# A change to a kernel

A Trainium2 kernel in raw Bass. Each change is traced through the code before it is run; then its result is given, and at the end why.

## The inputs

The reference program's inputs, by name, type and shape:

~~~text
x: float32 [16, 256, 512]
ctx_2048: float32 [16, 256, 512]
mask_Bx1x2048_fk1: float32 [16, 1, 512]
L0_attn_w_q: float32 [512, 2048]
L0_attn_w_kv: float32 [512, 1024]
L0_attn_w_dense: float32 [2048, 512]
L0_xattn_Wq: float32 [256, 256]
L0_xattn_bq: float32 [256]
L0_xattn_Wk: float32 [256, 256]
L0_xattn_bk: float32 [256]
L0_xattn_Wv: float32 [256, 256]
L0_xattn_bv: float32 [256]
L0_ffn_Wg: float32 [8, 512]
L0_ffn_W1: float32 [8, 256, 512]
L0_ffn_W2: float32 [8, 512, 256]
L0_ffn_W3: float32 [8, 256, 512]
L0_ffn_bias: float32 [8]
~~~

## The kernel

This version passes the check below. Parts that the changes do not touch are left out, as marked.

~~~python
from contextlib import ExitStack
import concourse.bass as bass
from concourse import mybir
F32 = mybir.dt.float32
F32R = mybir.dt.float32r
BF16 = mybir.dt.bfloat16
I32 = mybir.dt.int32
ACT = mybir.ActivationFunctionType
ALU = mybir.AluOpType
AX = mybir.AxisListType
P = 128
BANK = 512
LN_EPS = 1e-5
# ... lines 14 to 17 left out
    eng.wait_ge(sem, value)
def attention_phase(nc, x_rows, w_q, w_kv, w_dense, xT_pairs, x1_rows, TOKENS, HIDDEN, SEQ, HEADS, GROUPS):
    D = P
    HALVES = 2
    G = GROUPS // HALVES
    HPG = HEADS // GROUPS
    NH = G * HPG
    TB = BANK // P
    KT = HIDDEN // P
    PAIRS = TOKENS // BANK
    UNITS = 2 * NH
    SCALE = float(D) ** -0.5
    FILLS = 16
    assert SEQ == 2 * P and FILLS == KT + G + TB // 2 + NH
    QW, KVW = NH * D, 2 * G * D
    XT_STEPS = {UNITS - 2: (0, 2), UNITS - 1: (2, KT)}
    NEG = -1.0e30
    with ExitStack() as ctx:
        def sb(name, shape, dt=F32):
            return ctx.enter_context(nc.sbuf_tensor(name, shape, dt))
        def psum(name, shape):
            return ctx.enter_context(nc.psum_tensor(name, shape, F32))
        def sem(name):
            return ctx.enter_context(nc.semaphore("a_" + name))
        def split_weights(name, shape):
            high = sb(name + "_h", shape, F32R)
            with nc.sbuf_tensor(name + "_raw", shape, F32) as raw:
                pass
            return [high, sb(name + "_l", shape, F32R)], raw
        wq, wq_raw = split_weights("wq", [P, KT, QW])
        wkv, wkv_raw = split_weights("wkv", [P, KT, KVW])
        wd, wd_raw = split_weights("wd", [P, NH, HIDDEN])
        x_in = sb("x_in", [P, TB, HIDDEN])
# ... lines 51 to 57 stand in the diff
        pT = [sb(f"pT_{s}", [P, 4, 3 * P], F32R) for s in "hl"]
        cT = [sb(f"cT_{s}", [P, G, HPG, BANK], F32R) for s in "hl"]
        ident = sb("ident", [P, P])
        ident_b = sb("ident_b", [P, P], BF16)
        causal = sb("causal", [P, P], BF16)
        stats = sb("stats", [P, TB, 6])
# ... lines 64 to 69 stand in the diff
        ps_proj = [psum(f"ps_proj{i}", [P, BANK]) for i in range(2)]
        ps_s = [psum(f"ps_s{i}", [P, BANK]) for i in range(2)]
        ps_pT = [psum(f"ps_pT{i}", [P, BANK]) for i in range(2)]
        ps_c = psum("ps_c", [P, BANK])
        ps_d = psum("ps_d", [P, BANK])
        consts = sem("consts")
        w_loaded = [sem(f"w_loaded{n}") for n in range(6)]
        w_high = sem("w_high")
        w_low = sem("w_low")
        x_loaded = sem("x_loaded")
        acc_loaded = sem("acc_loaded")
        stored = sem("stored")
        stats_done = sem("stats_done")
        aggr_done = sem("aggr_done")
        veps_done = sem("veps_done")
        rstd_done = sem("rstd_done")
        xn_done = sem("xn_done")
        xT_stored = sem("xT_stored")
        xT_loaded = sem("xT_loaded")
        proj_filled = sem("proj_filled")
# ... lines 90 to 95 stand in the diff
        probs_done_first = sem("probs_done_first")
        probs_done = sem("probs_done")
        pT_filled = sem("pT_filled")
        pT_high = sem("pT_high")
        pT_low = sem("pT_low")
        c_filled = sem("c_filled")
        c_high = sem("c_high")
        c_low = sem("c_low")
        d_filled = sem("d_filled")
        d_added = sem("d_added")
        def dense_bank(g, n):
            return ps_c if g == G - 1 and n % 2 else ps_d
        def unit(u):
            return 2 * (u // 4) + u % 2, u // 2 % 2
        def heads_context(c, n):
            m, b = unit(2 * n)
            return c[:, m // HPG, m % HPG:m % HPG + 2, b * SEQ:(b + 1) * SEQ]
        def given(kind, half):
            return kind == "turn" or half == 1 and kind != "last"
        def made(kind, half):
            return kind == "plain" and half == 0
        def tokens(rows, pair):
            return rows[pair].rearrange("(n p) h -> p n h", p=P)
        def chunks(half):
            out = []
            for part in range(2):
                at = (slice(None), slice(None), slice(part * G * D, (part + 1) * G * D))
                c0 = (part * GROUPS + half * G) * D
                out.append((wkv[0][at], wkv[1][at], wkv_raw[at],
                            w_kv[:, c0:c0 + G * D].rearrange("(k p) e -> p k e", p=P)))
            for part in range(2):
                k0, k1 = part * KT // 2, (part + 1) * KT // 2
                at = (slice(None), slice(k0, k1), slice(None))
                out.append((wq[0][at], wq[1][at], wq_raw[at],
                            w_q[k0 * P:k1 * P, half * QW:(half + 1) * QW].rearrange("(k p) e -> p k e", p=P)))
            for part in range(2):
                h0, h1 = part * NH // 2, (part + 1) * NH // 2
                at = (slice(None), slice(h0, h1), slice(None))
# ... lines 134 to 151 left out
        with nc.Block() as block:
# ... lines 153 to 174 left out
                        sp.wait_ge(proj_filled, FILLS * t + KT + G + 2)
                        load_weights(1, KV)
                    wait_alone(sp, stored, 16 * (t + 1), (consts, 6))
                    rows = x_rows if half == 0 else x1_rows
                    sp.dma_start(acc[:], tokens(rows, t - half * PAIRS)).then_inc(acc_loaded, 16)
                    if kind == "turn":
                        sp.wait_ge(xT_stored, 32 * PAIRS)
                    if given(kind, half):
                        wait_alone(sp, proj_filled, FILLS * (t + 1), (consts, 6))
                        for i in range(2):
                            sp.dma_start(xT[i][:].bitcast(F32), xT_pairs[t + 1 - PAIRS, i]).then_inc(xT_loaded, 16)
                    if kind == "turn":
                        load_weights(1, QUERY)
                    if kind != "last":
                        wait_alone(sp, d_added, G * TB * (t + 1) + 1, (consts, 6))
                        sp.dma_start(tokens(x1_rows, t - half * PAIRS), acc[:]).then_inc(stored, 16)
                    else:
                        for n in range(TB):
                            sp.wait_ge(d_added, TB * (G * t + G - 1) + n + 1 + 1)
                            sp.dma_start(tokens(x1_rows, t - half * PAIRS)[:, n, :], acc[:, n, :]).then_inc(stored, 16)
                pairs(body)(sp)
                sp.wait_ge(stored, 16 * (HALVES * PAIRS + TB))
            @block.gpsimd
            def _(pool):
                nc.gpsimd.memset(ident[:], 0.0).then_inc(consts, 1)
                nc.gpsimd.memset(causal[:], 0.0).then_inc(consts, 1)
                nc.gpsimd.memset(minus_half[:], -0.5).then_inc(consts, 1)
                pool.wait_ge(consts, 3)
                nc.gpsimd.affine_select(out=ident[:], in_=ident[:], compare_op=ALU.not_equal, fill=1.0, base=0,
                                        pattern=[[-1, P]], channel_multiplier=1).then_inc(consts, 1)
                nc.gpsimd.affine_select(out=causal[:], in_=causal[:], compare_op=ALU.is_ge, fill=NEG, base=0,
                                        pattern=[[-1, P]], channel_multiplier=1).then_inc(consts, 1)
                pool.wait_ge(consts, 5)
                nc.gpsimd.tensor_copy(ident_b[:], ident[:]).then_inc(consts, 1)
                def norm_scale(t):
                    wait_alone(pool, aggr_done, TB * (t + 1), (consts, 6))
                    nc.gpsimd.tensor_scalar(veps[:], mv[:, :, 1], LN_EPS, None, ALU.add).then_inc(veps_done, 1)
                    pool.wait_ge(veps_done, t + 1)
                    nc.gpsimd.tensor_tensor(veps[:], veps[:], minus_half[:], ALU.pow).then_inc(rstd_done, 1)
                norm_scale(0)
                def body(t, kind, half):
                    for u in range(UNITS):
                        s = u % 2
                        wait_alone(pool, rinv_done, UNITS * t + u + 1, (consts, 6))
                        nc.gpsimd.tensor_scalar(probs[:, s, P:3 * P], probs[:, s, P:3 * P], rinv[:, s, 1:2], None,
                                                ALU.mult).then_inc(probs_done, 1)
                        if u == TB + 3 and made(kind, half):
                            norm_scale(t + 1)
                pairs(body)(pool)
            @block.scalar
            def _(act):
                def inputs_high(t):
                    for j in range(KT):
                        act.wait_ge(proj_filled, FILLS * t + j + 1)
                        nc.scalar.activation(xT[0][:, j, :], ps_proj[j % 2][:], ACT.Copy).then_inc(proj_high, 1)
                def keys_high(t):
                    for g in range(G):
                        act.wait_ge(proj_filled, FILLS * t + KT + g + 1)
                        nc.scalar.activation(kT[0][:, g, :], ps_proj[g % 2][:], ACT.Copy).then_inc(proj_high, 1)
                def values(t, n):
                    act.wait_ge(proj_filled, FILLS * t + KT + G + n + 1)
                    nc.scalar.activation(v[0][:, 2 * n:2 * n + 2, :], ps_proj[n % 2][:], ACT.Copy).then_inc(proj_high, 1)
                def query(t, m):
                    act.wait_ge(proj_filled, FILLS * t + 8 + m + 1)
                    nc.scalar.activation(qT[0][:, m % 4, :], ps_proj[m % 2][:], ACT.Copy, scale=SCALE).then_inc(proj_high, 1)
# ... lines 240 to 249 stand in the diff
                def context(t, n):
                    act.wait_ge(c_filled, NH * t + n + 1)
                    nc.scalar.activation(heads_context(cT[0], n), ps_c[:].rearrange("p (h q) -> p h q", h=2),
                                         ACT.Copy).then_inc(c_high, 1)
                def weights_high(half, n):
                    high, _low, raw, _src = chunks(half)[n]
                    act.wait_ge(w_loaded[n], 16 * (half + 1))
                    nc.scalar.activation(high, raw, ACT.Copy).then_inc(w_high, 1)
                for n in KV:
                    weights_high(0, n)
                inputs_high(0)
                for n in QUERY:
                    weights_high(0, n)
                keys_high(0)
                for n in range(2):
                    weights_high(0, DENSE[n])
# ... lines 266 to 276 stand in the diff
                        if u % 2 == 1 and u >= 3:
                            context(t, (u - 3) // 2)
                        if u >= 1:
                            probs_transposed(t, u - 1)
                        if u == UNITS - 1 and given(kind, half):
                            act.wait_ge(proj_filled, FILLS * (t + 1) + KT)
                            act.sem_inc(proj_high, KT)
                        if u in XT_STEPS and made(kind, half):
                            if u == UNITS - 2:
                                act.wait_ge(xT_stored, 32 * (t + 1))
                            for j in range(*XT_STEPS[u]):
                                act.wait_ge(proj_filled, FILLS * (t + 1) + j + 1)
                                nc.scalar.activation(xT[0][:, j, :], ps_proj[j % 2][:], ACT.Copy).then_inc(proj_high, 1)
                        if kind == "turn" and u in SPLIT_AT_TURN[0]:
                            weights_high(1, SPLIT_AT_TURN[0][u])
                        if kind == "fresh" and u in SPLIT_AT_FRESH[0]:
                            weights_high(1, SPLIT_AT_FRESH[0][u])
                    probs_transposed(t, UNITS - 1)
                    if kind == "turn":
                        weights_high(1, QUERY[1])
                    if not last:
                        for g in range(G):
                            act.wait_ge(proj_filled, FILLS * (t + 1) + KT + g + 1)
                            nc.scalar.activation(kT[0][:, g, :], ps_proj[g % 2][:], ACT.Copy).then_inc(proj_high, 1)
                    context(t, NH - 1)
                    if not last:
                        for n in range(2):
# ... lines 304 to 309 stand in the diff
            def _(dve):
                def low(dst, ps, h):
                    return nc.vector.tensor_tensor(dst, ps, h.bitcast(F32), ALU.subtract)
                def row_stats(t, n):
                    if n == 0:
                        dve.wait_ge(x_loaded, 16 * (t + 1))
                    nc.vector.bn_stats(stats[:, n, :], x_in[:, n, :]).then_inc(stats_done, 1)
                def mean_and_variance(t):
                    wait_alone(dve, stats_done, TB * (t + 1), (consts, 6))
                    for n in range(TB):
                        nc.vector.bn_aggr(mv[:, n, :], stats[:, n, :]).then_inc(aggr_done, 1)
                def apply_norm(t, n):
                    if n == 0:
                        dve.wait_ge(rstd_done, t + 1)
                    nc.vector.tensor_scalar(xn[:, n, :], x_in[:, n, :], mv[:, n, 0:1], veps[:, n:n + 1],
                                            ALU.subtract, ALU.mult).then_inc(xn_done, 1)
                def xT_low(t, j0=0, j1=KT):
                    for j in range(j0, j1):
                        dve.wait_ge(proj_high, FILLS * t + j + 1)
                        low(xT[1][:, j, :], ps_proj[j % 2][:], xT[0][:, j, :]).then_inc(proj_low, 1)
                def k_low(t):
                    for g in range(G):
                        dve.wait_ge(proj_high, FILLS * t + KT + g + 1)
                        low(kT[1][:, g, :], ps_proj[g % 2][:], kT[0][:, g, :]).then_inc(proj_low, 1)
                def v_low(t, n):
                    dve.wait_ge(proj_high, FILLS * t + KT + G + n + 1)
                    src = v[0][:, 2 * n:2 * n + 2, :].rearrange("p a b -> p (a b)")
                    dst = v[1][:, 2 * n:2 * n + 2, :].rearrange("p a b -> p (a b)")
                    low(dst, ps_proj[n % 2][:], src).then_inc(proj_low, 1)
                def q_low(t, m):
                    dve.wait_ge(proj_high, FILLS * t + 8 + m + 1)
                    nc.vector.scalar_tensor_tensor(qT[1][:, m % 4, :], ps_proj[m % 2][:], SCALE,
                                                   qT[0][:, m % 4, :].bitcast(F32), ALU.mult,
                                                   ALU.subtract).then_inc(proj_low, 1)
# ... lines 344 to 351 stand in the diff
                    dve.wait_ge(exp_done, UNITS * t + u + 1)
                    nc.vector.reciprocal(rinv[:, s, :], rowsum[:, s, :]).then_inc(rinv_done, 1)
                    dve.wait_ge(rinv_done, UNITS * t + u + 1)
                    nc.vector.tensor_scalar(probs[:, s, 0:P], probs[:, s, 0:P], rinv[:, s, 0:1], None,
                                            ALU.mult).then_inc(probs_done_first, 1)
                def pT_low_part(t, u):
                    dve.wait_ge(pT_high, UNITS * t + u + 1)
                    low(pT[1][:, u % 4, :], ps_pT[u % 2][:, 0:3 * P], pT[0][:, u % 4, :]).then_inc(pT_low, 1)
                def c_low_part(t, n):
                    dve.wait_ge(c_high, NH * t + n + 1)
                    low(heads_context(cT[1], n), ps_c[:].rearrange("p (h q) -> p h q", h=2),
                        heads_context(cT[0], n)).then_inc(c_low, 1)
                def add_dense(t, g, n):
                    if g == 0 and n == 0:
                        dve.wait_ge(acc_loaded, 16 * (t + 1))
                    dve.wait_ge(d_filled, TB * (G * t + g) + n + 1)
                    nc.vector.tensor_tensor(acc[:, n, :], dense_bank(g, n)[:], acc[:, n, :], ALU.add).then_inc(d_added, 1)
                dve.sem_inc(c_low, 1)
                dve.sem_inc(d_added, 1)
                def weights_low(half, n):
                    high, low_part, raw, _src = chunks(half)[n]
                    dve.wait_ge(w_high, half * NCH + n + 1)
                    nc.vector.tensor_tensor(low_part, raw, high.bitcast(F32), ALU.subtract).then_inc(w_low, 1)
                for n in range(TB):
                    row_stats(0, n)
                mean_and_variance(0)
                for n in range(TB):
                    apply_norm(0, n)
                for n in KV:
                    weights_low(0, n)
                xT_low(0)
                for n in QUERY:
                    weights_low(0, n)
# ... lines 385 to 447 left out
            def _(pe):
                def product3(out, w, w_at, m, m_at, first=True, last=True):
                    for a, b, st, en in ((0, 0, first, False), (0, 1, False, False), (1, 0, False, last)):
                        ins = nc.tensor.matmul(out, w[a][w_at], m[b][m_at], start=st, stop=en)
                    return ins
# ... lines 453 to 459 left out
                    for j in range(j0, j1):
                        bank_free(FILLS * t + j)
                        for n in range(TB):
                            ins = nc.tensor.transpose(ps_proj[j % 2][:, n * P:(n + 1) * P], xn[:, n, j * P:(j + 1) * P], ident[:])
                        ins.then_inc(proj_filled, 1)
                def k_fill(t, g):
                    if g == 0:
                        pe.wait_ge(proj_low, FILLS * t + KT)
                    bank_free(FILLS * t + KT + g)
                    for kt in range(KT):
                        ins = product3(ps_proj[g % 2][:], wkv, (slice(None), kt, slice(g * D, (g + 1) * D)),
                                       xT, (slice(None), kt, slice(None)), kt == 0, kt == KT - 1)
                    ins.then_inc(proj_filled, 1)
                def v_fill(t, n):
                    bank_free(FILLS * t + KT + G + n)
                    for i in range(2):
                        blk = 2 * n + i
                        for kt in range(KT):
                            ins = product3(ps_proj[n % 2][:, i * G * D:(i + 1) * G * D],
                                           xT, (slice(None), kt, slice(blk * P, (blk + 1) * P)),
                                           wkv, (slice(None), kt, slice(G * D, 2 * G * D)), kt == 0, kt == KT - 1)
                    ins.then_inc(proj_filled, 1)
                def q_fill(t, m, part):
                    if part == 0:
                        bank_free(FILLS * t + 8 + m)
                    for kt in range(part * KT // 2, (part + 1) * KT // 2):
                        ins = product3(ps_proj[m % 2][:], wq, (slice(None), kt, slice(m * D, (m + 1) * D)),
                                       xT, (slice(None), kt, slice(None)), kt == 0, kt == KT - 1)
                    if part == 1:
                        ins.then_inc(proj_filled, 1)
                def scores(t, u):
                    m, b = unit(u)
# ... lines 492 to 503 stand in the diff
                    for m in range(2):
                        for part in range(2):
                            q_fill(t, m, part)
                    scores(t, 0)
                def transposes(t, u):
                    s = u % 2
                    pe.wait_ge(probs_done_first, UNITS * t + u + 1)
                    pe.wait_ge(probs_done, UNITS * t + u + 1)
                    for j in range(3):
                        ins = nc.tensor.transpose(ps_pT[s][:, j * P:(j + 1) * P], probs[:, s, j * P:(j + 1) * P], ident[:])
                    ins.then_inc(pT_filled, 1)
                def values_product(t, n):
                    m, b = unit(2 * n)
                    g, s = m // HPG, 2 * n % 4
                    pe.wait_ge(pT_low, UNITS * t + 2 * n + 2)
                    pe.wait_ge(c_low, NH * t + n + 1)
                    if n == 0:
                        pe.wait_ge(d_added, TB * G * t + 1)
                    vs = slice(g * D, (g + 1) * D)
                    c = ps_c[:].rearrange("p (h q) -> p h q", h=2)
                    product3(c, v, (slice(None), 2 * b, vs),
                             pT, (slice(None), slice(s, s + 2), slice(0, 2 * P)), True, False)
                    ins = product3(c[:, :, P:2 * P], v, (slice(None), 2 * b + 1, vs),
                                   pT, (slice(None), slice(s, s + 2), slice(2 * P, 3 * P)), False, True)
                    ins.then_inc(c_filled, 1)
                def dense(t, g, n):
                    if n == 0:
                        pe.wait_ge(c_low, NH * t + (g + 1) * HPG + 1)
                    if g < G - 1:
                        pe.wait_ge(d_added, TB * (G * t + g) + n + 1)
                    elif n == 0:
                        pe.wait_ge(d_added, TB * (G * t + g) + 1)
                    elif n >= 2:
                        pe.wait_ge(d_added, TB * (G * t + g) + n - 1 + 1)
                    for j in range(HPG):
                        ins = product3(dense_bank(g, n)[:], cT, (slice(None), g, j, slice(n * P, (n + 1) * P)),
                                       wd, (slice(None), g * HPG + j, slice(None)), j == 0, j == HPG - 1)
# ... lines 541 to 593 left out
def cross_attention_phase(nc, x1_seq, context_seq, mask, mask_cols, w_qT, b_q, w_kT, b_k, w_vT, b_v, aux_dram, rinv_dram, x2_seq, route, size):
    B, C, T = x1_seq.shape
# ... lines 596 to 598 left out
    CT = C // P
    TBL = T // P
# ... lines 601 to 606 left out
    UNITS = 2 * TBL
# ... lines 608 to 611 left out
    assert T == BANK and DH == 16 and QUADS == 4 and CT == 2 and TBL == 4
    with ExitStack() as ctx:
        def sb(name, shape, dt=F32):
            return ctx.enter_context(nc.sbuf_tensor("b_" + name, shape, dt))
        def psum(name, shape):
            return ctx.enter_context(nc.psum_tensor("b_" + name, shape, F32))
        def sem(name):
            return ctx.enter_context(nc.semaphore("b_" + name))
        stack = sb("stack", [P, QUADS, 2, 2, T], F32R)
        probs = sb("probs", [P, 2, 2, 2, T])
        v_stack = sb("v_stack", [P, TBL, C // DH, 32])
        v_raw = sb("v_raw", [P, TBL, C])
        w = {n: [sb(f"w{n}_{s}", [P, CT, C], F32R) for s in "hl"] for n in "qkv"}
        w_stage = sb("w_stage", [P, 3, CT, C])
        bias = {n: sb(f"bias_{n}", [P, 2]) for n in "qk"}
# ... lines 627 to 630 left out
        xs = [sb(f"x_{s}", [P, CT, T], F32R) for s in "hl"]
        cs = [sb(f"c_{s}", [P, CT, T], F32R) for s in "hl"]
# ... lines 633 to 637 left out
        mask_rows, one_minus, neg_row = (probs[0:B, 0, i // 2, i % 2, :] for i in range(3))
        max_rows = probs[0:B, 1].rearrange("b p i t -> b (p i) t").rearrange("b (r s) t -> b r s t", r=2)
        stats = sb("stats", [P, CT, 6])
        mv = sb("mv", [P, CT, 2])
        rstd = sb("rstd", [P, CT])
        shift = sb("shift", [P, CT])
        minus_half = sb("minus_half", [P, CT])
        ident = sb("ident", [P, P])
        negmax = sb("negmax", [P, TBL, 2, 2])
# ... lines 647 to 656 left out
        ps_s = [psum(f"ps_s{i}", [P, 2, BANK]) for i in range(3)]
        ps_p = psum("ps_p", [P, BANK])
        ps_o = psum("ps_o", [P, BANK])
# ... lines 660 to 709 left out
        PIECES = {(0, 1): ("k1", 1), (0, 2): ("q0", 1), (0, 3): ("q1", 1), (2, 1): ("v0", 1), (2, 2): ("v1", 1),
                  (3, 3): ("k0", 2)}
        TILES = ["k0", "k1", "q0", "q1"]
# ... lines 713 to 790 left out
        def spread(q, i):
            return slice(SIDE * i + q, SIDE * (i + 1), QUADS)
# ... lines 793 to 799 left out
        def load_bias(eng, n, src):
            with nc.allow_non_contiguous_dma(reason="a small vector"):
                heads = src.rearrange("(u d p i) h -> h u i d p", u=2, d=DH, p=2, i=2)
                for q in range(QUADS):
                    for i in range(2):
                        eng.dma_start(bias[n][spread(q, i), :], heads[q // 2, q % 2, i]).then_inc(bias_loaded[n], 16)
        W_AT = {"k": 0, "q": 1, "v": 2}
        W_PARTS = {"k": 1, "q": 2, "v": 3}
        FIRST_BANKS = {"k0": ps_p[:], "k1": ps_s[0][:, 0, :], "q0": ps_s[0][:, 1, :], "q1": ps_s[1][:, 0, :],
                       "v0": ps_s[1][:, 1, :], "v1": ps_s[2][:, 0, :]}
# ... lines 810 to 813 left out
        free, then_free, last_free = ps_s[FREE], *(ps_s[i] for i in SLOTS["last"][-2:])
        x_banks = [free[:, 0, :], free[:, 1, :], then_free[:, 0, :], then_free[:, 1, :]]
        route_sync, route_gpsimd, route_scalar, route_vector, route_tensor = route(ctx, (x_banks, ps_p[:], (ps_o[:], last_free[:, 0, :]), last_free[:, 1, :]))
        with nc.Block() as block:
# ... lines 818 to 965 left out
            def _(pool):
                route_constants, route_shifts, route_send = route_gpsimd(pool)
                nc.gpsimd.memset(ident[:], 0.0).then_inc(consts, 1)
                nc.gpsimd.memset(minus_half[:], -0.5).then_inc(consts, 1)
# ... lines 970 to 974 left out
                def norm_scale(b):
                    wait_alone(pool, aggr_done, CT * (b + 1), (consts, 5))
                    nc.gpsimd.tensor_scalar(rstd[:], mv[:, :, 1], LN_EPS, None, ALU.add).then_inc(norm_step, 1)
                    pool.wait_ge(norm_step, 3 * b + 1)
                    nc.gpsimd.tensor_tensor(rstd[:], rstd[:], minus_half[:], ALU.pow).then_inc(norm_step, 1)
                    pool.wait_ge(norm_step, 3 * b + 2)
                    nc.gpsimd.tensor_tensor(shift[:], mv[:, :, 0], rstd[:], ALU.mult).then_inc(norm_step, 1)
# ... lines 982 to 1011 left out
                def residual(b, g, q):
# ... lines 1013 to 1019 left out
                    nc.gpsimd.tensor_tensor(y[:, q, :], r_b[:, q, :], x_res[:, q, :], ALU.add).then_inc(y_done, 1)
# ... lines 1021 to 1092 left out
            def _(act):
                route_load, apply, copy_rows, copy_logits, exponentials, route_weights_high, route_finish = route_scalar(act)
                load_bias(act, "k", b_k)
                def weight_high(name):
                    act.wait_ge(w_loaded[name], 16)
                    if name == "v":
                        nc.scalar.activation(w["v"][0][:], w_stage[:, W_AT["v"], :, :], ACT.Copy).then_inc(w_high, 1)
                        return
                    for k in range(CT):
                        for p in range(2):
                            ins = nc.scalar.activation(
                                w[name][0][:, k, p * P:(p + 1) * P].rearrange("c (i d q) -> c q i d", q=QUADS, i=2),
                                head_cols(w_stage[:, W_AT[name], k, :], p), ACT.Copy)
                    ins.then_inc(w_high, 1)
                def context_high(b):
# ... lines 1108 to 1110 left out
                    nc.scalar.activation(cs[0][:], c_in[:], ACT.Copy).then_inc(cs_high, 1)
# ... lines 1112 to 1114 left out
                def normalised_part(b, k):
# ... lines 1116 to 1119 left out
                    nc.scalar.activation(xn[:, k, :], x_in[:, k, :], ACT.Identity, bias=shift[:, k:k + 1],
                                         scale=rstd[:, k:k + 1]).then_inc(xn_done, 1)
                def x_high(b):
                    act.wait_ge(xn_done, CT * (b + 1))
                    nc.scalar.activation(xs[0][:], xn[:], ACT.Copy).then_inc(xs_high, 1)
                def tile_high_part(b, s, name):
# ... lines 1126 to 1131 left out
                    nc.scalar.activation(tiles[s][:, SPLIT[n][0], p, :], raw[n][:, p, :], ACT.Copy).then_inc(tile_high, 1)
                def negmax_rows(where, b, q):
# ... lines 1134 to 1138 left out
                    nc.scalar.activation(nm_rows[:], ps_p[0:2 * HQ, :], ACT.Copy).then_inc(nm_rows_done, 1)
                def exps(where, b, q, k, p):
                    act.wait_ge(e_filled, e_no(b, q, k, p) + 1)
                    ps = ps_s[slot_of(kind(where), ("E", q, k, p))]
                    nc.scalar.activation(probs[:, k % 2, p, :, :], ps[:], ACT.Exp, scale=0.25).then_inc(e_done, 1)
                def output(g, q):
# ... lines 1145 to 1147 left out
                    nc.scalar.activation(o_sb[:, q, :], ps_o[:], ACT.Copy).then_inc(o_out, 1)
# ... lines 1149 to 1160 left out
                def body(b, s, first, tail, last):
                    g = QUADS * b
                    where = (b, "last" if last else "tail" if tail else "body")
                    for q, k in TURNS:
# ... lines 1165 to 1174 left out
                        if not last:
                            for name, at in (("k0", (0, 1)), ("k1", (0, 2)), ("q0", (0, 3)), ("q1", (1, 0))):
# ... lines 1177 to 1252 left out
            def _(dve):
                block_stats, mean_and_variance, row_stats, choose, place_rows, route_constants, route_weights_low, route_finish = route_vector(dve)
                def weight_low(name):
# ... lines 1256 to 1260 left out
                    for k in range(CT):
                        for p in range(2):
                            cols = (slice(None), k, slice(p * P, (p + 1) * P))
# ... lines 1264 to 1268 left out
                def normalise(b):
# ... lines 1270 to 1273 left out
                    for k in range(CT):
                        nc.vector.bn_aggr(mv[:, k, :], stats[:, k, :]).then_inc(aggr_done, 1)
# ... lines 1276 to 1293 left out
                aux_op(nc.vector.tensor_scalar(one_minus, mask_rows, -1.0, 1.0, ALU.mult, ALU.add))
# ... lines 1295 to 1302 left out
                def raw_tile(where, b, name, ahead):
# ... lines 1304 to 1309 left out
                    nc.vector.scalar_tensor_tensor(raw[n][:, p, :], small_bank(where, name, ahead), bias[n][:, p:p + 1], mask_b[:], ALU.add,
                                                   ALU.mult).then_inc(raw_done, 1)
                def raw_values(where, b, i, ahead):
# ... lines 1313 to 1316 left out
                    nc.vector.tensor_tensor(v_raw[:, 2 * i:2 * i + 2, :], bank.rearrange("p (k c) -> p k c", k=2),
                                            bias_v[:, None, :].to_broadcast([P, 2, C]), ALU.add).then_inc(vbias_done, 1)
                def maximum(where, b, q, k, p):
# ... lines 1320 to 1323 left out
                    ps = ps_s[slot_of(where, ("M", q, k, p))]
                    nc.vector.tensor_reduce(negmax[:, k, p, :], ps[:], AX.X, ALU.max, negate=True).then_inc(m_reduced, 1)
                def split_maxima(g):
                    highs, lows = (nm_split[:, :, :, s, :].rearrange("t k i p -> t k p i") for s in range(2))
                    dve.wait_ge(m_reduced, UNITS * (g + 1))
                    nc.vector.tensor_copy(highs.bitcast(F32R), negmax[:]).then_inc(nm_high, 1)
                    dve.wait_ge(nm_high, g + 1)
                    nc.vector.tensor_tensor(lows.bitcast(F32R), negmax[:], highs, ALU.subtract).then_inc(nm_low, 1)
# ... lines 1332 to 1347 left out
                raw_tile(None, 0, "q0", 0)
# ... lines 1349 to 1394 left out
                def last_residual(q):
# ... lines 1396 to 1400 left out
                    nc.vector.tensor_tensor(y[:, q, :], r_b[:, q, :], x_res[:, q, :], ALU.add).then_inc(y_done, 1)
# ... lines 1402 to 1420 left out
            def _(pe):
# ... lines 1422 to 1468 left out
                def score_slot(where, before, b, fill):
# ... lines 1470 to 1476 left out
                    return ps_s[slot_of(where, fill)]
                def max_scores(where, before, b, q, k, p):
# ... lines 1479 to 1484 left out
                    for i in range(2):
                        rows = slice(SIDE * i, SIDE * i + MAXROWS)
# ... lines 1487 to 1489 left out
                def exp_scores(where, before, b, q, k, p):
# ... lines 1491 to 1493 left out
                    for i in range(2):
                        rows = slice(SIDE * i, SIDE * i + EXPROWS)
# ... lines 1496 to 1498 left out
                def values_product(g, q, k, part=0, parts=1):
                    cols = slice(T // parts * part, T // parts * (part + 1))
# ... lines 1501 to 1505 left out
                    for h in range(HQ):
                        ins = nc.tensor.matmul(ps_o[32 * h:32 * h + 32, cols], v_stack[:, k, HQ * q + h, :],
                                               probs[:, k % 2, h // 2, h % 2, cols], start=(k == 0 and part == 0), stop=(k == TBL - 1))
# ... lines 1509 to 1626 left out
def experts_scratch(nc):
    E, T, H = 8, 4096, 512
    return [nc.dram_tensor("rows_by_expert", [E * (T + P) + P, H + 4], F32, kind="Internal").ap()]
def routing(nc, ctx, x2_rows, out, w_gT, w_13T, w_2T, bias, rows, w13, w13_raw, RAW_APART, RAW_FIRST, SPLIT_FIRST, w13_split, xn, above, equal, logits_T, started, xT, w2, w2_loaded,
# ... lines 1631 to 1636 left out
    def sb(name, shape, dt=F32):
        return ctx.enter_context(nc.sbuf_tensor("r_" + name, shape, dt))
    def sem(name):
        return ctx.enter_context(nc.semaphore("r_" + name))
# ... lines 1641 to 1643 left out
    minus_half = sb("minus_half", [P, 2, TB])
    stats = sb("stats", [P, GROUPS, TB, 6])
    mv = sb("mv", [P, GROUPS, TB, 2])
# ... lines 1647 to 1690 left out
        bank = logits_bank if G < WOVEN else rows_banks[G % 2]
        return bank[:, 0:TB * E].rearrange("p (n e) -> p n e", e=E)
    def ps_c(G):
        bank = count_bank if G else logits_bank
# ... lines 1695 to 1731 left out
    def sync_parts(sp):
# ... lines 1733 to 1736 left out
        def load_small():
            sp.dma_start(wg_raw[:], w_gT.rearrange("(k p) e -> p k e", p=P)).then_inc(small_loaded, 16)
            sp.dma_start(bias_b[:], bias.to_broadcast([P, E])).then_inc(small_loaded, 16)
# ... lines 1740 to 1762 left out
    def gpsimd_parts(pool):
        def constants():
            nc.gpsimd.memset(ident[:], 0.0).then_inc(consts, 1)
            nc.gpsimd.memset(minus_half[:], -0.5).then_inc(consts, 1)
# ... lines 1767 to 1786 left out
        def shifts(first, n):
            last = first + n
            pool.wait_ge(aggr_done, TB * last)
            nc.gpsimd.tensor_scalar(rstd[:, first:last], mv[:, first:last, :, 1], LN_EPS, None, ALU.add).then_inc(norm_step, n)
            pool.wait_ge(norm_step, 3 * first + n)
            nc.gpsimd.tensor_tensor(rstd[:, first:last], rstd[:, first:last], minus_half[:, 0:n], ALU.pow).then_inc(norm_step, n)
            pool.wait_ge(norm_step, 3 * first + 2 * n)
            nc.gpsimd.tensor_tensor(shift[:, first:last], mv[:, first:last, :, 0], rstd[:, first:last], ALU.mult).then_inc(norm_step, n)
# ... lines 1795 to 1803 left out
    def scalar_parts(act):
        def apply(G, n):
            act.wait_ge(shift_done, G + 1)
            nc.scalar.activation(group_rows(G)[:, n, 0:H], group_rows(G)[:, n, 0:H], ACT.Identity,
                                 bias=shift[:, G, n:n + 1], scale=rstd[:, G, n:n + 1]).then_inc(xn_done, 1)
        def copy(G, n):
# ... lines 1810 to 1812 left out
            nc.scalar.activation(xT[G % 2][:, :, n * P:(n + 1) * P], x_banks[x_bank(G, n)].rearrange("p (k t) -> p k t", k=KT),
                                 ACT.Copy).then_inc(xT_copied, 1)
        def copy_logits(G):
# ... lines 1816 to 1818 left out
            nc.scalar.activation(logits_T[:], ps_rT, ACT.Copy).then_inc(logits_copied, 1)
        def exponentials(G):
# ... lines 1821 to 1823 left out
            nc.scalar.activation(ez[G % 2][:], ps_r(G), ACT.Exp, scale=-1.0).then_inc(ez_done, 1)
        def weights_high(e):
            act.wait_ge(w13_loaded[e >= RAW_APART], 16 * (RAW_APART if e < RAW_APART else RAW_FIRST - RAW_APART))
            raw = w13_raw[:, e] if e < RAW_APART else w13[1][:, e].bitcast(F32)
            nc.scalar.activation(w13[0][:, e], raw, ACT.Copy).then_inc(w13_split[0], 1)
# ... lines 1829 to 1836 left out
    def vector_parts(dve):
# ... lines 1838 to 1847 left out
        def mean_and_variance(G):
            dve.wait_ge(stats_done, TB * (G + 1))
            for n in range(TB):
                v.bn_aggr(mv[:, G, n, :], stats[:, G, n, :]).then_inc(aggr_done, 1)
# ... lines 1852 to 1859 left out
        def choose(G):
# ... lines 1861 to 1863 left out
            then(v.tensor_scalar(ez[G % 2][:], ez[G % 2][:], 1.0, None, ALU.add))
            then(v.reciprocal(sig[:], ez[G % 2][:]))
            then(v.tensor_tensor(score[:], sig[:], bias_b[:, None, :].to_broadcast([P, TB, E]), ALU.add))
# ... lines 1867 to 1869 left out
            then(v.tensor_tensor(above[:], above[:], equal[:], ALU.add))
            then(v.tensor_reduce(rank[:], above[:], AX.X, ALU.add))
            v.tensor_scalar(chosen_bf[:, 0:TB, :], rank[:], 1.5, None, ALU.is_lt).then_inc(chosen_done, 1)
        def place_rows(G):
# ... lines 1874 to 1877 left out
            then(v.tensor_reduce(total[:], weight[:], AX.X, ALU.add))
# ... lines 1879 to 1881 left out
            then(v.tensor_reduce(x[:, :, W0:W1 + 1], picked[:], AX.X, ALU.add))
            then(v.tensor_tensor(place[:], is_rank[:, :, 0, :], expert_no[:, None, :].to_broadcast([P, TB, E]), ALU.mult))
            then(v.tensor_reduce(x[:, :, BEST], place[:], AX.X, ALU.add))
            v.tensor_scalar(x[:, :, TOKEN], token_in_group, float(GT * G), None, ALU.add)
            dve.wait_ge(counted, G + 1)
            then(v.tensor_tensor(place[:], ps_c(G)[:, 0:TB, :], next_row[:, None, :].to_broadcast([P, TB, E]), ALU.add))
            then(v.tensor_tensor(picked[:], is_rank[:], place[:, :, None, :].to_broadcast([P, TB, 2, E]), ALU.mult))
            then(v.tensor_reduce(place_rank[:], picked[:], AX.X, ALU.add))
            then(v.tensor_tensor(next_row[:], next_row[:], ps_c(G)[:, TB, :], ALU.add))
            v.tensor_copy(place_int[G][:], place_rank[:]).then_inc(placed, 1)
        def constants():
# ... lines 1893 to 1899 left out
            v.tensor_scalar(pad_rows[:, TOKEN:ROW], token_in_group[:, 0:1], float(T), None, ALU.add).then_inc(numbers, 1)
            dve.wait_ge(numbers, 7)
            dve.wait_ge(small_loaded, 32)
        def finish():
# ... lines 1904 to 1909 left out
            then(v.tensor_reduce(n_tiles[:], more_rows[:], AX.X, ALU.add))
            for e in range(E):
                then(v.tensor_tensor(first_tile[:, e + 1:e + 2], first_tile[:, e:e + 1], n_tiles[:, e:e + 1], ALU.add))
            then(v.tensor_tensor(started[:], tile_no[:, :, None].to_broadcast([P, TILES, E - 1]),
                                 first_tile[:, None, 1:E].to_broadcast([P, TILES, E - 1]), ALU.is_ge))
            then(v.tensor_reduce(tile_expert[:], started[:], AX.X, ALU.add))
            then(v.tensor_tensor(started[:], started[:], n_tiles[:, None, 0:E - 1].to_broadcast([P, TILES, E - 1]), ALU.mult))
            then(v.tensor_reduce(tile_first[:], started[:], AX.X, ALU.add))
# ... lines 1918 to 1922 left out
            for i in range(2):
                then(v.tensor_scalar(sent[:, i, :], halves[:, 1 - i:1 - i + TILES], -16.0, None, ALU.add))
                then(v.tensor_tensor(sent[:, i, :], sent[:, i, :], tile_opens[:], ALU.mult))
                then(v.tensor_scalar(sent_before[:, i, :], sent[:, i, :], 16.0, None, ALU.add))
            then(v.tensor_scalar(tile_row[:], tile_expert[:], float(REGION), -float(PAD_ROW), ALU.mult, ALU.add))
            then(v.scalar_tensor_tensor(tile_row[:], tile_first[:], float(P), tile_row[:], ALU.mult, ALU.add))
            then(v.tensor_tensor(tile_row[:], tile_row[:], tile_used[:], ALU.mult))
            then(v.tensor_scalar(tile_row_int[:], tile_row[:], float(PAD_ROW), None, ALU.add))
# ... lines 1931 to 1970 left out
def context_and_experts_phase(nc, out, cross, w_gT, w_13T, w_2T, bias, rows):
    GT, H = BANK, out.shape[1]
    GROUPS = (out.shape[0] - P) // GT
    x2_rows = out[0:GROUPS * GT].rearrange("(g n) h -> g n h", n=GT)
    T = GROUPS * GT
# ... lines 1976 to 1980 left out
    assert GT == BANK and 2 * FF == BANK and H == BANK and E == GROUPS
# ... lines 1982 to 1988 left out
    with ExitStack() as ctx:
        def sb(name, shape, dt=F32):
            return ctx.enter_context(nc.sbuf_tensor("c_" + name, shape, dt))
# ... lines 1992 to 2011 left out
        w13_split = [ctx.enter_context(nc.semaphore(f"c_w13_split_{s}")) for s in "hl"]
        def route(route_ctx, banks):
            _kept = [route_ctx.enter_context(nc.sbuf_tensor("c_" + name, shape, dt)) for name, shape, dt in KEPT]
            return routing(nc, route_ctx, x2_rows, out, w_gT, w_13T, w_2T, bias, rows, w13, w13_raw, RAW_APART, RAW_FIRST, SPLIT_FIRST, w13_split, xn, above, equal, logits_T,
# ... lines 2016 to 2021 left out
def run_experts(nc, rows, out, w_13T, w13, w13_split, RAW_FIRST, SPLIT_FIRST, w2, w2_loaded, ident, tile_expert, tile_expert_int, tile_row_int, sent_before, KEPT,
                KT, FT, FF, H, E, W0, W1, BEST, TOKEN, ROW, TILES, PASSES):
    LAST_ROW = rows.shape[0] - P
    with ExitStack() as ctx:
        def sb(name, shape, dt=F32):
            return ctx.enter_context(nc.sbuf_tensor("e_" + name, shape, dt))
        def psum(name, shape):
            return ctx.enter_context(nc.psum_tensor("e_" + name, shape, F32))
        def sem(name):
            return ctx.enter_context(nc.semaphore("e_" + name))
        row = [sb(f"row{i}", [P, ROW]) for i in range(2)]
        xT = [sb(f"xT_{s}", [P, 2, KT, P], F32R) for s in "hl"]
        gate = sb("gate", [P, FF])
        g = sb("g", [P, FF])
        gT = [sb(f"gT_{s}", [P, FT, P], F32R) for s in "hl"]
# ... lines 2037 to 2046 left out
        w2_of = [[sb(f"w2_{s}{i}", [P, FT, H], F32R) for s in "hl"] for i in range(2)]
# ... lines 2048 to 2071 left out
        with nc.Block() as block:
# ... lines 2073 to 2082 left out
            def _(pool):
                def add_to_tokens(u, i):
# ... lines 2085 to 2089 left out
                    nc.gpsimd.indirect_dma_start(out, bass.IndirectOffsetOnAxis(place_int[i][:], 0), y[i][:], None,
                                                 compute_op=ALU.add).then_inc(y_out[i], 16)
# ... lines 2092 to 2101 left out
            def _(act):
                def high(u, i):
                    act.wait_ge(x_transposed, u + 1)
                    nc.scalar.activation(xT[0][:, i], ps_x[i][:], ACT.Copy).then_inc(x_high, 1)
                def gT_copy(u):
                    act.wait_ge(g_transposed, u + 1)
                    nc.scalar.activation(gT[0][:], ps_g[:], ACT.Copy).then_inc(gT_high, 1)
                def down_weights_high(u, i):
                    if not isinstance(u, int) or u >= 2:
                        act.wait_ge(gT_low, u - 1)
                    nc.scalar.activation(w2_of[i][0][:], w2[:, expert_at(act, u), :, :].rearrange("p o f h -> p (o f) h"),
                                         ACT.Copy)
                def y_copy(u, t, i):
# ... lines 2115 to 2117 left out
                    nc.scalar.activation(y[i][:], ps_y[i][:], ACT.Copy).then_inc(y_copied, 1)
# ... lines 2119 to 2131 left out
                def weights_high(e):
                    if e >= RAW_FIRST:
                        act.wait_ge(w13_loaded[e % 2], 16 * ((e - RAW_FIRST) // 2 + 1))
                    nc.scalar.activation(w13[0][:, e], w13[1][:, e].bitcast(F32), ACT.Copy).then_inc(w13_split[0], 1)
# ... lines 2136 to 2147 left out
            def _(dve):
# ... lines 2149 to 2155 left out
                def meta(u, t, i):
# ... lines 2157 to 2165 left out
                    v.scalar_tensor_tensor(weight[i][:], row[i][:, W1:W1 + 1], not_best[:], best_weight[:],
                                           ALU.mult, ALU.add).then_inc(meta_done, 1)
# ... lines 2168 to 2264 left out
def decoder_layer(nc, x, context, mask, mask_cols, a_wq, a_wkv, a_wd, x_wq, x_bq, x_wk, x_bk, x_wv, x_bv,
                  f_wg, f_w13, f_w2, f_bias, out):
    B, S, H = x.shape
    GROUPS = 4
# ... lines 2269 to 2273 left out
    def by_512(t):
        return t.rearrange("(g b) s h -> g (b s) h", b=BANK // S)
    xT_pairs = nc.dram_tensor("normalised_x_split", [B * S // BANK, 2, P, H // P, BANK], F32, kind="Internal").ap()
# ... lines 2277 to 2285 left out
    B, S, H = a["x"].shape
# ... lines 2287 to 2316 left out
~~~

## The check

Each version is built for the chip and then run in the instruction-level simulator with its race detector on. The run must end, and the outputs must be finite and agree with the reference within bounds. A version can fail by a data race, a semaphore race, a deadlock, NaN or inf, wrong values, a read of memory that it has not written, or a refusal by the build. The simulator fills memory that was never written with NaN and refuses most reads of bytes that still belong to an earlier tile.

## Change 1, to the kernel above

~~~diff
--- before.py
+++ after.py
@@ -51,7 +51,8 @@
         acc = sb("acc", [P, TB, HIDDEN])
         xn = sb("xn", [P, TB, HIDDEN])
         xT = [sb(f"xT_{s}", [P, KT, BANK], F32R) for s in "hl"]
-        kT = [sb(f"kT_{s}", [P, G, BANK], F32R) for s in "hl"]
+        kT_both = sb("kT", [P, 2, G, BANK], F32R)
+        kT = [kT_both[:, i] for i in range(2)]
         v = [sb(f"v_{s}", [P, TB, G * D], F32R) for s in "hl"]
         qT = [sb(f"qT_{s}", [P, 4, BANK], F32R) for s in "hl"]
         probs = sb("probs", [P, 2, 3 * P])
@@ -64,6 +65,8 @@
         mv = sb("mv", [P, TB, 2])
         veps = sb("veps", [P, TB])
         minus_half = sb("minus_half", [P, TB])
+        by_low = sb("by_low", [P, 2, P])
+        first_scores_sum = sb("first_scores_sum", [P, 2, P])
         negmax = sb("negmax", [P, 2, 2])
         rowsum = sb("rowsum", [P, 2, 2])
         rinv = sb("rinv", [P, 2, 2])
@@ -81,8 +84,7 @@
         stored = sem("stored")
         stats_done = sem("stats_done")
         aggr_done = sem("aggr_done")
-        veps_done = sem("veps_done")
-        rstd_done = sem("rstd_done")
+        rstd_step = sem("rstd_step")
         xn_done = sem("xn_done")
         xT_stored = sem("xT_stored")
         xT_loaded = sem("xT_loaded")
@@ -90,6 +92,7 @@
         proj_high = sem("proj_high")
         proj_low = sem("proj_low")
         s_filled = sem("s_filled")
+        first_block = sem("first_block")
         max_done = sem("max_done")
         exp_done = sem("exp_done")
         rinv_done = sem("rinv_done")
@@ -208,9 +211,9 @@
                 nc.gpsimd.tensor_copy(ident_b[:], ident[:]).then_inc(consts, 1)
                 def norm_scale(t):
                     wait_alone(pool, aggr_done, TB * (t + 1), (consts, 6))
-                    nc.gpsimd.tensor_scalar(veps[:], mv[:, :, 1], LN_EPS, None, ALU.add).then_inc(veps_done, 1)
-                    pool.wait_ge(veps_done, t + 1)
-                    nc.gpsimd.tensor_tensor(veps[:], veps[:], minus_half[:], ALU.pow).then_inc(rstd_done, 1)
+                    nc.gpsimd.tensor_scalar(veps[:], mv[:, :, 1], LN_EPS, None, ALU.add).then_inc(rstd_step, 1)
+                    pool.wait_ge(rstd_step, 2 * t + 1)
+                    nc.gpsimd.tensor_tensor(veps[:], veps[:], minus_half[:], ALU.pow).then_inc(rstd_step, 1)
                 norm_scale(0)
                 def body(t, kind, half):
                     for u in range(UNITS):
@@ -240,10 +243,14 @@
                 def probs_transposed(t, u):
                     act.wait_ge(pT_filled, UNITS * t + u + 1)
                     nc.scalar.activation(pT[0][:, u % 4, :], ps_pT[u % 2][:, 0:3 * P], ACT.Copy).then_inc(pT_high, 1)
+                def products_by_low(t, u):
+                    s = u % 2
+                    act.wait_ge(s_filled, UNITS * t + u + 1)
+                    nc.scalar.activation(by_low[:, s, :], ps_s[s][:, 3 * P:], ACT.Copy).then_inc(first_block, 1)
                 def exponentials(t, u):
                     s = u % 2
                     act.wait_ge(max_done, UNITS * t + u + 1)
-                    nc.scalar.activation(probs[:, s, 0:P], ps_s[s][:, 0:P], ACT.Exp, bias=negmax[:, s, 0:1],
+                    nc.scalar.activation(probs[:, s, 0:P], first_scores_sum[:, s, :], ACT.Exp, bias=negmax[:, s, 0:1],
                                          accum_out=rowsum[:, s, 0:1])
                     nc.scalar.activation(probs[:, s, P:3 * P], ps_s[s][:, P:3 * P], ACT.Exp,
                                          bias=negmax[:, s, 1:2], accum_out=rowsum[:, s, 1:2]).then_inc(exp_done, 1)
@@ -266,11 +273,13 @@
                     values(0, n)
                 query(0, 0)
                 query(0, 1)
+                products_by_low(0, 0)
                 exponentials(0, 0)
                 def body(t, kind, half):
                     last = kind == "last"
                     for u in range(UNITS):
                         if u:
+                            products_by_low(t, u)
                             exponentials(t, u)
                         if u % 2 and (u + 3) // 2 < NH:
                             query(t, (u + 3) // 2)
@@ -304,6 +313,7 @@
                             values(t + 1, n)
                         query(t + 1, 0)
                         query(t + 1, 1)
+                        products_by_low(t + 1, 0)
                         exponentials(t + 1, 0)
                 pairs(body)(act)
             @block.vector
@@ -320,7 +330,7 @@
                         nc.vector.bn_aggr(mv[:, n, :], stats[:, n, :]).then_inc(aggr_done, 1)
                 def apply_norm(t, n):
                     if n == 0:
-                        dve.wait_ge(rstd_done, t + 1)
+                        dve.wait_ge(rstd_step, 2 * (t + 1))
                     nc.vector.tensor_scalar(xn[:, n, :], x_in[:, n, :], mv[:, n, 0:1], veps[:, n:n + 1],
                                             ALU.subtract, ALU.mult).then_inc(xn_done, 1)
                 def xT_low(t, j0=0, j1=KT):
@@ -343,9 +353,11 @@
                                                    ALU.subtract).then_inc(proj_low, 1)
                 def maxima(t, u):
                     s = u % 2
-                    dve.wait_ge(s_filled, UNITS * t + u + 1)
-                    nc.vector.tensor_reduce(negmax[:, s, 0:1], ps_s[s][:, 0:P], AX.X, ALU.max, negate=True)
-                    nc.vector.tensor_reduce(negmax[:, s, 1:2], ps_s[s][:, P:3 * P], AX.X, ALU.max,
+                    dve.wait_ge(first_block, 2 * (UNITS * t + u) + 1)
+                    nc.vector.tensor_tensor(first_scores_sum[:, s, :], ps_s[s][:, 0:P], by_low[:, s, :], ALU.add).then_inc(first_block, 1)
+                    nc.vector.tensor_reduce(negmax[:, s, 1:2], ps_s[s][:, P:3 * P], AX.X, ALU.max, negate=True)
+                    dve.wait_ge(first_block, 2 * (UNITS * t + u) + 2)
+                    nc.vector.tensor_reduce(negmax[:, s, 0:1], first_scores_sum[:, s, :], AX.X, ALU.max,
                                             negate=True).then_inc(max_done, 1)
                 def normaliser(t, u):
                     s = u % 2
@@ -492,12 +504,13 @@
                     g, s = m // HPG, u % 2
                     if b == 0:
                         pe.wait_ge(proj_low, FILLS * t + 8 + m + 1)
-                    for qb in range(2):
-                        c0, n = qb * P, (qb + 1) * P
-                        q0 = b * SEQ + qb * P
-                        product3(ps_s[s][:, c0:c0 + n], qT, (slice(None), m % 4, slice(q0, q0 + P)),
-                                 kT, (slice(None), g, slice(b * SEQ, b * SEQ + n)), qb == 0, False)
-                    diagonal = ps_s[s][:].rearrange("p (c k) -> p c k", c=BANK // P)[:, 0:3:2, :]
+                    blocks = ps_s[s][:].rearrange("p (c k) -> p c k", c=BANK // P)
+                    q0 = b * SEQ
+                    nc.tensor.matmul(blocks[:, 0:4:3, :], qT[0][:, m % 4, q0:q0 + P], kT_both[:, :, g, q0:q0 + P], start=True, stop=False)
+                    nc.tensor.matmul(blocks[:, 0, :], qT[1][:, m % 4, q0:q0 + P], kT[0][:, g, q0:q0 + P], start=False, stop=False)
+                    product3(ps_s[s][:, P:3 * P], qT, (slice(None), m % 4, slice(q0 + P, q0 + 2 * P)),
+                             kT, (slice(None), g, slice(q0, q0 + 2 * P)), False, False)
+                    diagonal = blocks[:, 0:3:2, :]
                     nc.tensor.matmul(diagonal, ident_b[:], causal[:, None, :].to_broadcast([P, 2, P]),
                                      start=False, stop=True).then_inc(s_filled, 1)
                 def first_scores(t):
~~~

### Trace

1. Hunks in order.
 - `kT` becomes two views of one tensor `kT_both` [P, 2, G, BANK], F32R.
 - New SBUF tensors `by_low` and `first_scores_sum`, [P, 2, P] fp32 each.
 - `veps_done` and `rstd_done` merge into `rstd_step`; new semaphore `first_block`.
 - GpSimd `norm_scale` and DVE `apply_norm` use the new `rstd_step` counts.
 - ScalarE gains `products_by_low`, called before every `exponentials`; the first Exp now reads `first_scores_sum`.
 - DVE `maxima` waits on `first_block`, adds two blocks, and reduces them in the opposite order.
 - PE `scores` uses blocks 0 and 3 of `ps_s[s]` for the first query block.

2. Sizes. `FILLS == KT + G + TB // 2 + NH` with 16, and the query offset 8 = KT + G + 2. `dense` writes HIDDEN columns into a [P, BANK] bank; taking HIDDEN = 512 gives KT = 4, G = 2, NH = 8, HPG = 4, UNITS = 16. SBUF bytes per partition, where each `raw` is freed before its low half is allocated:
 - weights 32768 + 16384 + 32768 = 81920;
 - `x_in`, `acc`, `xn` 24576; `xT` 16384; `kT` 8192; `v` 8192; `qT` 16384;
 - `probs` 3072; `pT` 12288; `cT` 32768;
 - `ident`, `ident_b`, `causal` 1024; small ones about 208.
 That is 205008 before and 207056 after, against about 212992 usable (208 KiB). Nearly 5.8 KiB remains, so it fits. The semaphore count is unchanged: two removed, two added.

3. Views. `kT[0][:, g, :]` is now a slice of `kT_both[:, 0]`, still [P, BANK]. ScalarE writes the high half and DVE the low half under these names, and both land in `kT_both`. The read `kT_both[:, :, g, q0:q0 + P]` has shape [P, 2, P], with its second dim stepping 1024 elements inside the partition; dim 0 remains the partitions. Who has written the low half by then? For b = 0, PE waits `proj_low` at `FILLS * t + 8 + m + 1`, beyond the key fills 5 and 6 of the pair. Units with b = 1 follow the same m with b = 0. Both halves are complete.

4. PSUM arithmetic. `blocks[:, 0:4:3, :]` selects blocks 0 and 3, 256 columns in one 2 KiB bank. The first matmul has `start=True`: block 0 = qh·kh, block 3 = qh·kl. The second adds ql·kh to block 0, where bits are set. `product3` into columns 128 to 383 has no start: is stale data added? As the Trainium skill's PSUM page states, a first matmul clears the bits of the whole bank over the written quadrants, so the first product there overwrites and the next two accumulate. Blocks 1 and 2 hold all three products. The causal matmul adds to 0 and 2, the diagonal blocks of both query halves. Block 0 plus block 3 is the former three-term sum plus mask. Order of summation changes only rounding; -1e30 remains dominating.

5. The `stop` flag never lands on block 3. Could a read of it be refused? The PSUM page says `last_mm` has no observable effect, and block 1 likewise receives only `stop=False` matmuls. The first matmul wrote block 3, so its bytes are written. Likely closed by block 1, which the kernel above already reads in the same state.

6. `first_block`, with U = UNITS·t + u. ScalarE raises it to 2U + 1, DVE's add to 2U + 2.
 - U = 0: ScalarE waits `s_filled` 1, copies, count 1; DVE waits 1, adds, count 2; DVE waits 2, reduces, `max_done` 1; ScalarE then passes `exponentials`.
 - U = 7: 15, then 16, by the same turns.
 - Last u = 15 of pair 0: 31 and 32; then `products_by_low(1, 0)` gives 33.
 Can ScalarE's increment for U + 1 stand in for DVE's add of U? In ScalarE's program `exponentials(t, u)` stands before the next `products_by_low`, and it waits `max_done` U + 1, which DVE raises only after its wait for 2U + 2. The increments alternate strictly, so each wait has one meaning.

7. DVE's add has one PSUM input, `ps_s[s][:, 0:P]`, and `by_low` from SBUF; its output is SBUF, legal. `negmax[:, s, 1:2]` is reduced without an increment before the one that raises `max_done`. The PSUM page describes VectorE's queue as strict FIFO, and the later reduce on that queue signals after it. The RAW on `first_scores_sum` has the explicit wait.

8. Bank sharing. ScalarE copies block 3 of `ps_s[s]`; might DVE read the same bank at once? DVE's `s_filled` wait is gone, but it starts after `first_block` odd, raised when the copy completes, and that copy followed `s_filled`. ScalarE's second Exp reads the bank after `max_done`. PE refills it two units later; the printed `scores` has no direct wait, and the PE body order that puts `transposes` in between is left out. The new readers all finish before `exp_done`, so they add nothing past the bank's old last reader.

9. Slot reuse. `by_low[:, s]` is rewritten at U + 2, after ScalarE has met `max_done` for U, hence after DVE's add. `first_scores_sum[:, s]` is rewritten by DVE at U + 2 only after `products_by_low` of U + 2, which completes behind the first Exp of U in ScalarE's queue. Neither can be overwritten early.

10. Deadlock: DVE's `maxima` for u + 1 now holds until ScalarE has finished iteration u. There ScalarE needs `probs_transposed(t, u - 1)`, thus `normaliser(u - 1)`; `context` at odd u needs `pT_low` to unit u - 2; `query` needs the older `q_low`. A cycle arises if DVE issues one of these after `maxima(u + 1)`. At u = 5: `normaliser(4)`, `pT_low` of unit 3, context 1, query 4. An order running one unit ahead, `maxima(u + 1)` then `normaliser(u)`, satisfies all. At the pair's end ScalarE makes keys, values and queries first, which the scores themselves require, then `products_by_low(t + 1, 0)`. DVE's body order is left out, so this rests partly unseen; no printed line forms a cycle.

11. `rstd_step`: at t = 0 counts 1 and 2; GpSimd waits 1, DVE waits 2. At t = 1 GpSimd waits 3, DVE 4. GpSimd alone increments, and its first increment of t cannot reach 2t + 2. No printed use of the old names remains.

12. Weighing: operands, space, sums and counts agree. The riskiest new access is DVE's read of `ps_s[s]` with no `s_filled` wait of its own; `dve.wait_ge(first_block, 2 * (UNITS * t + u) + 1)` closes it. The residual risk is a cycle through the unprinted DVE order. The forecast is a pass.

Verdict before the run: it passes the check (chance of passing: 85 in 100).

### Result

The version passed the check. It also gave the right result on a Trainium2 chip.

## Why change 1 passed

A near version failed with a data race:

~~~text
PsumBankConflict: PSUM bank conflict (core 0): Activation READ(ps_s0) and the earlier DVE READ(ps_s0) both use PSUM bank 2, partitions 0-31, and nothing orders them: the earlier instruction is DVE instruction #29 and engine Activation is only synchronized with DVE instructions through #27.
Prior Instruction I-1571 : DVE TensorReduce wait:S[a_s_filled]>=1 out=[dt.float32@negmax_set+1:[[4, 128], [1, 1]]] in=[dt.float32@ps_s0_set+128:[[512, 128], [1, 256]]] op=AluOpType.max axis=AxisListType.X negate=True 
[cut]
~~~

From that version to this one (the hunks that bear on the fault; 3 others are left out):

~~~diff
--- before.py
+++ after.py
@@ -94,6 +93,5 @@
         proj_low = sem("proj_low")
         s_filled = sem("s_filled")
-        by_low_done = sem("by_low_done")
-        sum_done = sem("sum_done")
+        first_block = sem("first_block")
         max_done = sem("max_done")
         exp_done = sem("exp_done")
@@ -249,5 +247,5 @@
                     s = u % 2
                     act.wait_ge(s_filled, UNITS * t + u + 1)
-                    nc.scalar.activation(by_low[:, s, :], ps_s[s][:, 3 * P:], ACT.Copy).then_inc(by_low_done, 1)
+                    nc.scalar.activation(by_low[:, s, :], ps_s[s][:, 3 * P:], ACT.Copy).then_inc(first_block, 1)
                 def exponentials(t, u):
                     s = u % 2
@@ -356,9 +354,8 @@
                 def maxima(t, u):
                     s = u % 2
-                    dve.wait_ge(s_filled, UNITS * t + u + 1)
+                    dve.wait_ge(first_block, 2 * (UNITS * t + u) + 1)
+                    nc.vector.tensor_tensor(first_scores_sum[:, s, :], ps_s[s][:, 0:P], by_low[:, s, :], ALU.add).then_inc(first_block, 1)
                     nc.vector.tensor_reduce(negmax[:, s, 1:2], ps_s[s][:, P:3 * P], AX.X, ALU.max, negate=True)
-                    dve.wait_ge(by_low_done, UNITS * t + u + 1)
-                    nc.vector.tensor_tensor(first_scores_sum[:, s, :], ps_s[s][:, 0:P], by_low[:, s, :], ALU.add).then_inc(sum_done, 1)
-                    dve.wait_ge(sum_done, UNITS * t + u + 1)
+                    dve.wait_ge(first_block, 2 * (UNITS * t + u) + 2)
                     nc.vector.tensor_reduce(negmax[:, s, 0:1], first_scores_sum[:, s, :], AX.X, ALU.max,
                                             negate=True).then_inc(max_done, 1)
~~~

The place most easily broken is the bank `ps_s[s]`. ScalarE's added `products_by_low` reads block 3 of it, and DVE's `maxima` reads blocks 0 to 2 of the same bank.

What keeps them apart is `dve.wait_ge(first_block, 2 * (UNITS * t + u) + 1)`. The odd count comes from the ScalarE copy's own `.then_inc(first_block, 1)`, so DVE's first read of the bank follows the copy, which itself follows `s_filled`. ScalarE's next read of the bank, the second Exp, follows `max_done`. The increments alternate, ScalarE odd and DVE even, because `exponentials(t, u)` waits for `max_done` before the next `products_by_low`.

In the near version DVE began on `s_filled` alone and reduced `ps_s[s][:, P:3 * P]` before it waited for `by_low_done`. The message names that pair: a DVE TensorReduce with `wait:S[a_s_filled]>=1` on `ps_s0` from element 128, and an Activation read of the same bank, partitions 0-31. The columns differ; the bank does not. The passing version puts the reduce after the `first_block` wait.

The deciding rule is in the message and in the Trainium skill's PSUM page: two engines may not access one bank and quadrant at once, two reads included. No run of the near version on a chip is shown.

The trace in hindsight. The trace reached the pass by the real cause. Step 8 decided it: it asked whether DVE might read the bank during ScalarE's copy, and closed that with the odd `first_block` count; step 6 showed that each wait has one meaning.

Step 10 assumed DVE's left-out body order, and step 8 left the PE order before a refill unseen. Step 2 took HIDDEN = 512; its sums recount to 205008 and 207056. The pass settles the doubt about a cycle and about space for the checked run.

To carry over. When a change gives a second engine a read of a PSUM bank, check that every access by the other engine to the same bank and quadrant, reads of other columns included, is ordered with that read by a wait that covers the completion of whichever comes first, and not merely by the wait for the fill.
